# A change to a kernel

A Trainium2 kernel in raw Bass. Each change is traced through the code before it is run; then its result is given, and at the end why.

## The inputs

From the reference program:

~~~python
kernel_name = 'mk_metaformer_d4_conv_nchw96_r4_1760fa'
~~~

The reference program's inputs, by name, type and shape:

~~~text
x: float32 [16, 24, 56, 56]
L0_conv_w_qkv: float32 [24, 288]
L0_conv_pos_emb: float32 [169, 3]
L0_conv_w_out: float32 [96, 24]
L0_conv_b_out: float32 [24]
L0_ffn_W1: float32 [96, 24]
L0_ffn_b1: float32 [96]
L0_ffn_W2: float32 [24, 96]
L0_ffn_b2: float32 [24]
L1_conv_in_proj_w: float32 [96, 24]
L1_conv_conv2d_w: float32 [48, 1, 3, 3]
L1_conv_m_in_proj_w: float32 [96, 48]
L1_conv_m_conv1d_w: float32 [48, 1, 3]
L1_conv_m_conv1d_b: float32 [48]
L1_conv_m_x_proj_w: float32 [35, 48]
L1_conv_m_dt_proj_w: float32 [48, 3]
L1_conv_m_dt_proj_b: float32 [48]
L1_conv_m_A_log: float32 [48, 16]
L1_conv_m_D: float32 [48]
L1_conv_m_out_proj_w: float32 [48, 48]
L1_conv_out_proj_w: float32 [24, 48]
L1_ffn_W1: float32 [96, 24]
L1_ffn_b1: float32 [96]
L1_ffn_W2: float32 [24, 96]
L1_ffn_b2: float32 [24]
L2_conv_xw: float32 [64, 24]
L2_conv_xb: float32 [64]
L2_conv_bcw: float32 [128, 24]
L2_conv_bcb: float32 [128]
L2_conv_dw: float32 [64, 24]
L2_conv_db: float32 [64]
L2_conv_yw: float32 [64, 64]
L2_conv_yb: float32 [64]
L2_conv_mw: float32 [64, 256]
L2_conv_mb: float32 [64]
L2_conv_gw: float32 [64, 256]
L2_conv_gb: float32 [64]
L2_conv_ow: float32 [24, 64]
L2_conv_ob: float32 [24]
L2_ffn_W1: float32 [96, 24]
L2_ffn_b1: float32 [96]
L2_ffn_W2: float32 [24, 96]
L2_ffn_b2: float32 [24]
L3_conv_W_is: float32 [96, 24, 1, 3]
L3_conv_b_is: float32 [96]
L3_conv_W_ss: float32 [96, 24, 3]
L3_conv_b_ss: float32 [96]
L3_ffn_W1: float32 [96, 24]
L3_ffn_b1: float32 [96]
L3_ffn_W2: float32 [24, 96]
L3_ffn_b2: float32 [24]
~~~

## The kernel

This version passes the check below. Parts that the changes do not touch are left out, as marked.

~~~python
from contextlib import ExitStack
import numpy as np
import concourse.bass as bass
from concourse import mybir
F32 = mybir.dt.float32
BF16 = mybir.dt.bfloat16
F16 = mybir.dt.float16
E5M2 = mybir.dt.float8e5
U8 = mybir.dt.uint8
ALU = mybir.AluOpType
ACT = mybir.ActivationFunctionType
AX = mybir.AxisListType
P = 128
IMAGES = 16
C = 24
SIDE = 56
PIXELS = SIDE * SIDE
G = 4
J = IMAGES // G
ROWS = 7
N = ROWS * SIDE
K = PIXELS // N
CHUNKS = J * K
PAD = SIDE + 2
PADDED = PAD * PAD + 4
NP_ = ROWS * PAD
HID = 4 * C
BANK = 512
def reached(eng, sem, value):
    if isinstance(value, int) and value <= 0:
        return
    eng.wait_ge(sem, value)
# ... lines 33 to 41 left out
    def sem(self, name):
        handle = self.ctx.enter_context(self.nc.semaphore(f"{self.tag}_{name}"))
        self.numbers.append(handle.num)
        return handle
# ... lines 46 to 52 left out
def load_exp_and_ln(nc):
    nc.scalar.add_instruction(mybir.InstLoadActFuncSet(
        name=nc.get_next_instruction_name(), act_func_set_id=EXP_AND_LN))
# ... lines 56 to 60 left out
def load_silu(nc):
    nc.scalar.add_instruction(mybir.InstLoadActFuncSet(
        name=nc.get_next_instruction_name(), act_func_set_id=SILU))
# ... lines 64 to 74 left out
        self.weights_in = buf.sem("weights_in")
        self.prepared = buf.sem("prepared")
UNROLL = 4
AHEAD = 6
def feed_forward_phase(nc, x, mixed_dram, normed_dram, out_dram, w, st, layer, by_image=False):
    with ExitStack() as ctx:
        buf = Buffers(nc, ctx, f"f{layer + 1}")
# ... lines 82 to 134 left out
        with nc.Block() as block:
# ... lines 136 to 257 left out
            def _(act):
# ... lines 259 to 264 left out
                def inverse_deviation(s, name, base, eps, reader, c):
                    act.wait_ge(s["varied"], c + 1 + base)
                    act.activation(logvar[name][:], var[name][:, 0:N], ACT.Ln,
                                   bias=eps[:, 0:1]).then_inc(s["logged"], 1)
# ... lines 269 to 299 left out
            def _(pe):
# ... lines 301 to 332 left out
                def front(c):
# ... lines 334 to 353 left out
def first_norm_phase(nc, x, normed_dram, w):
    with ExitStack() as ctx:
        buf = Buffers(nc, ctx, "n0")
# ... lines 357 to 365 left out
        weights_in, edges, prepared = (buf.sem(n) for n in ("weights_in", "edges", "prepared"))
# ... lines 367 to 369 left out
        centred, squared, varied, logged, scaled, done = (buf.sem(n) for n in (
# ... lines 371 to 469 left out
def program(nc, w, out):
    with ExitStack() as ctx:
        buf = Buffers(nc, ctx, "all")
        x = buf.sbuf("x", [P, J * PIXELS])
        normed = nc.dram_tensor("normed", [IMAGES, C, PADDED], F32, kind="Internal").ap()
# ... lines 475 to 487 left out
WIN = 7
T = WIN * WIN
# ... lines 490 to 492 left out
HT = HEADS * T
def attention_phase(nc, w, x, normed, mixed):
    with ExitStack() as ctx:
        buf = Buffers(nc, ctx, "att")
# ... lines 497 to 523 left out
        weights_in = buf.sem("weights_in")
        set_up = buf.sem("set_up")
        folded = buf.sem("folded")
# ... lines 527 to 543 left out
        with nc.Block() as block:
            @block.sync
            def _(sp):
                for tile, name in ((wq, "att_wq"), (wk, "att_wk"), (wv, "att_wv"), (wo, "att_wo"),
                                   (b_out, "att_b"), (ident, "ident")):
                    sp.dma_start(tile[:], w[name]).then_inc(weights_in, 16)
                sp.wait_ge(set_up, 4)
                for p in range(2):
                    sp.dma_start(xw[p][32:32 + T], w["att_onehot"]).then_inc(weights_in, 16)
                    sp.dma_start(keys[p][32:32 + T], w["att_bias"]).then_inc(weights_in, 16)
# ... lines 554 to 561 left out
                sp.wait_ge(weights_in, 10 * 16)
# ... lines 563 to 565 left out
            def _(pool):
                pool.wait_ge(weights_in, 10 * 16)
# ... lines 568 to 580 left out
                def normalize(c, p):
                    pool.wait_ge(shared, c + 1)
                    pool.tensor_tensor(prob[p][:, :, 0:T], prob[p][:, :, 0:T],
                                       share[p][:].unsqueeze(2).to_broadcast(
                                           [P, PAIRS * HEADS, T]), ALU.mult).then_inc(normal, 1)
# ... lines 586 to 595 left out
            def _(pe):
                pe.wait_ge(weights_in, 10 * 16)
# ... lines 598 to 602 left out
                mm.then_inc(folded, 1)
# ... lines 604 to 661 left out
            def _(act):
# ... lines 663 to 676 left out
                def exponentials(c, p):
                    act.wait_ge(shifted, c + 1)
                    act.activation(prob[p][:, :, 0:T], prob[p][:, :, 0:T], ACT.Exp
                                   ).then_inc(exped, 1)
# ... lines 681 to 700 left out
            def _(dve):
# ... lines 702 to 710 left out
                dve.wait_ge(folded, 1)
# ... lines 712 to 719 left out
                def subtract_maximum(c, p):
# ... lines 721 to 728 left out
                    ).then_inc(shifted, 1)
# ... lines 730 to 733 left out
                def sums(c, p):
                    dve.wait_ge(exped, c + 1)
                    dve.tensor_reduce(total[p][:], prob[p][:, :, 0:T], AX.X, ALU.add
                                      ).then_inc(summed, 1)
                    dve.wait_ge(summed, c + 1)
                    dve.reciprocal(share[p][:], total[p][:]).then_inc(shared, 1)
                def finish(c, p, n_left):
                    dve.wait_ge(mixed_up, c + 1)
                    reached(dve, left[p], n_left * 16)
                    dve.tensor_scalar(
                        result[p][:].rearrange("c r (w s) -> c w r s", w=WINS),
                        ps_out[0:C, 0:N].rearrange("c (w r s) -> c w r s", w=WINS, r=WIN),
                        b_out[:, 0:1], None, ALU.add).then_inc(resulted, 1)
                dve.wait_ge(weights_in, 10 * 16)
# ... lines 748 to 757 left out
D = 2 * C
STATES = 16
DT_RANK = 3
SMALL = 2.0 ** -6
HALF = 64
MT = 8 * SIDE
STAGES = PIXELS // MT
DUOS = IMAGES // 2
ITEMS = STAGES * DUOS
DB = D // 8
PASSES = STAGES * DB
STEPS = PASSES * 8
TAP_N = 8 * PAD
TAPS_5, TAPS_4 = 5, 4
# ... lines 772 to 777 stand in the diff
        steps_d = nc.dram_tensor("dram_steps", [STAGES, IMAGES, D, 2, MT], F32, kind="Internal").ap()
        zs_d = nc.dram_tensor("dram_zs", [STAGES, IMAGES, D, MT], F32, kind="Internal").ap()
        ys_d = nc.dram_tensor("dram_ys", [STAGES, IMAGES, D, MT], F32, kind="Internal").ap()
        gs_d = nc.dram_tensor("dram_gs", [ITEMS, P, MT], F32, kind="Internal").ap()
        bc_d = nc.dram_tensor("dram_bc", [STAGES, IMAGES, 2 * STATES, MT], F32, kind="Internal").ap()
        win_5 = buf.sbuf("win_5", [TAPS_5 * C, 2, P])
        win_4 = buf.sbuf("win_4", [TAPS_4 * C, 2, P])
        win2 = buf.sbuf("win2", [P, 3, P])
        win_z = buf.sbuf("win_z", [P, P])
        w_dt = buf.sbuf("w_dt", [P, P])
        w_bc = buf.sbuf("w_bc", [P, HALF])
        w_mo = buf.sbuf("w_mo", [P, P])
        w_out = buf.sbuf("w_out", [P, HALF])
        wx_dt = buf.sbuf("wx_dt", [DT_RANK, D])
        wdt = buf.sbuf("wdt", [DT_RANK, D])
        ident = buf.sbuf("ident", [P, P])
        skips = buf.sbuf("skips", [P, DB, P])
        a_neg = buf.sbuf("a_neg", [P, DB * STATES])
        skip_col = buf.sbuf("skip_col", [P, DB])
        conv_b = buf.sbuf("conv_b", [P, 1])
        dt_b = buf.sbuf("dt_b", [P, 1])
        consts = buf.sbuf("consts", [P, 6])
        below, above, quad_b, quad_c, log_b, zero = (consts[:, i:i + 1] for i in range(6))
        bs = buf.sbuf("bs", [P, STATES, MT])
        cs = buf.sbuf("cs", [P, STATES, MT])
# ... lines 803 to 807 left out
        kept = buf.sbuf("kept", [P, DB * STATES])
        taps_5 = [[buf.sbuf(f"taps_5{p}{i}", [TAPS_5 * C, TAP_N]) for i in range(2)]
                  for p in range(2)]
        taps_4 = [[buf.sbuf(f"taps_4{p}{i}", [TAPS_4 * C, TAP_N]) for i in range(2)]
                  for p in range(2)]
        xg = [buf.sbuf(f"xg{p}", [P, 2 + MT]) for p in range(2)]
        tails = buf.sbuf("tails", [P, DUOS, 2])
# ... lines 815 to 817 left out
        bcs = buf.sbuf("bcs", [HALF, MT])
        dt = buf.sbuf("dt", [P, MT])
        mag = buf.sbuf("mag", [P, MT])
        rv = buf.sbuf("rv", [P, MT])
        ex = quad = buf.sbuf("ex", [P, MT])
        ln1 = buf.sbuf("ln1", [P, MT])
        es = buf.sbuf("es", [P, MT])
        yt = [buf.sbuf(f"yt{p}", [P, MT]) for p in range(2)]
        gt = [buf.sbuf(f"gt{p}", [P, MT]) for p in range(2)]
        yi = buf.sbuf("yi", [P, MT])
        res = [buf.sbuf(f"res{p}", [HALF, MT]) for p in range(2)]
        ps_a = buf.psum("ps_a", [P, BANK])
        ps_b = buf.psum("ps_b", [P, BANK])
        ps_c = buf.psum("ps_c", [P, BANK])
# ... lines 832 to 839 stand in the diff
        b_in = [buf.sem(f"b_in{g}") for g in range(4)]
        c_in = [buf.sem(f"c_in{g}") for g in range(4)]
        yg_in = [buf.sem(f"yg_in{p}") for p in range(2)]
        left = [buf.sem(f"left{p}") for p in range(2)]
        y_out = [buf.sem(f"y_out{p}") for p in range(2)]
        xm_out, zs_out, bc_out, dt_out = (buf.sem(n) for n in (
            "xm_out", "zs_out", "bc_out", "dt_out"))
        gs_out = [buf.sem(f"gs_out{p}") for p in range(2)]
        (front_a, front_b, conved, zeed, dted, bced, mixed_out, finished, skipped,
         accumulated) = (buf.sem(n) for n in (
             "front_a", "front_b", "conved", "zeed", "dted", "bced", "mixed_out", "finished",
             "skipped", "accumulated"))
        (silu_a, silu_b, silu_m, silu_z, absed, relued, exped, excess, lned, bc_copied, yi_copied,
# ... lines 853 to 863 stand in the diff
        def done(i):
# ... lines 865 to 894 stand in the diff
                        sp.dma_start(dram(s)[2 * q + i],
                                     tile[HALF * i:HALF * i + D, :]).then_inc(sem, 16)
                def store_xm(m):
                    sp.wait_ge(silu_m, m + 1)
# ... lines 899 to 908 left out
                def store_bc(m):
                    s, q = divmod(m, DUOS)
                    sp.wait_ge(bc_copied, m + 1)
                    sp.dma_start(bc_d[s, 2 * q:2 * q + 2].rearrange("i r n -> (i r) n"), bcs[:]).then_inc(bc_out, 16)
                def load_steps(p):
                    s, b = divmod(p, DB)
                    if b == 0:
                        sp.wait_ge(dt_out, 32 * DUOS * (s + 1))
                        sp.wait_ge(xm_out, 32 * DUOS * (s + 1))
# ... lines 918 to 921 left out
                def load_z(p):
                    s, b = divmod(p, DB)
                    if b == 0:
                        sp.wait_ge(zs_out, 32 * DUOS * (s + 1))
                    reached(sp, y_out[p % 2], 16 * (p // 2))
                    sp.dma_start(zy[p % 2][:], zs_d[s, :, 8 * b:8 * b + 8]).then_inc(zy_in[p % 2], 16)
                def load_rows(tile, s, row, sem):
# ... lines 929 to 931 left out
                def load_b(s, g):
                    if g == 0:
                        sp.wait_ge(bc_out, 16 * DUOS * (s + 1))
                    reached(sp, driven, 16 * DB * (s - 1) + 16 * (DB - 1) + 4 * g + 4)
                    load_rows(bs[:, 4 * g:4 * g + 4, :], s, 4 * g, b_in[g])
                def load_c(s, g):
                    reached(sp, weighed, 8 * DB * (s - 1) + 8 * (DB - 1) + 2 * g + 2)
                    load_rows(cs[:, 4 * g:4 * g + 4, :], s, STATES + 4 * g, c_in[g])
# ... lines 940 to 943 left out
                def load_gated(r):
                    s, q = divmod(r, DUOS)
                    if q == 0:
                        for p in range(2):
                            sp.wait_ge(y_out[p], 16 * (DB // 2) * (s + 1))
                        for p in range(2):
                            sp.wait_ge(gs_out[p], 8 * DUOS * (s + 1))
                    reached(sp, mixed_out, r - 1)
                    reached(sp, gated, r - 1)
                    for i in range(2):
                        sp.dma_start(yt[r % 2][HALF * i:HALF * i + D, :], ys_d[s, 2 * q + 1 - i]
                                     ).then_inc(yg_in[r % 2], 16)
                    sp.dma_start(gt[r % 2][:], gs_d[r]).then_inc(yg_in[r % 2], 16)
                def store_result(r):
                    s, q = divmod(r, DUOS)
                    sp.wait_ge(taken, r + 1)
# ... lines 960 to 979 stand in the diff
                        if k == 0 and previous is not None:
                            store_bc(previous)
                        if k == 1 and item(j - LAG + 1) is not None:
                            load_gated(j - LAG + 1)
                        if k == 3 and r_done is not None:
                            store_result(r_done)
                        if k == 3 and item(j + LEAD + 1) is not None:
                            load_taps(j + LEAD + 1)
                        if k == 4 and previous is not None:
                            store_dt(previous)
                        if k == 5 and inner is not None:
                            store_xm(inner)
# ... lines 992 to 1010 stand in the diff
                        mm = pe.matmul(ps[:, 0:MT], weights[:, i, :], rows[:, :, 0:SIDE],
                                       start=(part == 0), stop=(part == 1))
                    mm.then_inc((front_a, front_b)[i], 1)
                def convolve(m):
                    pe.wait_ge(silu_b, m + 1)
                    pe.wait_ge(carried, 2 * m + 2)
                    reached(pe, bc_copied, m)
                    for tap in range(3):
                        mm = pe.matmul(ps_c[:, 0:MT], win2[:, tap, :], xg[m % 2][:, tap:tap + MT],
                                       start=(tap == 0), stop=(tap == 2))
# ... lines 1021 to 1025 left out
                def project_dt(m):
                    pe.wait_ge(silu_m, m + 1)
                    pe.wait_ge(silu_b, min(m + 2, ITEMS))
                    pe.matmul(ps_b[:, 0:MT], w_dt[:], xm[:], start=True, stop=True
                              ).then_inc(dted, 1)
                def project_bc(m):
                    pe.matmul(ps_c[0:HALF, 0:MT], w_bc[:], xm[:], start=True, stop=True
                              ).then_inc(bced, 1)
# ... lines 1034 to 1057 left out
                for j in range(FIRST, LAST):
                    front, inner, r = item(j + LEAD), item(j + LEAD - 1), item(j - LAG)
                    for k in range(6):
                        t = 6 * j + k - 1
                        if k == 3 and inner is not None:
                            reached(pe, taken, done(j - LAG))
                            convolve(inner)
                            project_z(inner)
# ... lines 1066 to 1070 left out
                            out_outer(j - LAG - 1, j + LEAD - 1)
                        if k == 1 and front is not None:
                            reached(pe, silu_a, front)
                            reached(pe, silu_z, done(front - 1))
                            reached(pe, yi_copied, done(j - LAG))
# ... lines 1076 to 1083 stand in the diff
                        if k == 4 and r is not None:
# ... lines 1085 to 1096 stand in the diff
                        reached(act, zeed, m - 1)
                        reached(act, gs_out[m % 2], 16 * (m // 2))
                    ps = (ps_a, ps_b)[i]
                    mine, other = (slice(0, HALF), slice(HALF, P)) if i == 0 else (
                        slice(HALF, P), slice(0, HALF))
# ... lines 1102 to 1104 left out
                def activate_inner(m):
                    act.wait_ge(conved, m + 1)
                    reached(act, xm_out, 32 * m)
                    reached(act, bced, m)
                    act.activation(xm[:], ps_c[:, 0:MT], ACT.Silu, bias=conv_b[:, 0:1]
                                   ).then_inc(silu_m, 1)
                def activate_z(m):
                    act.wait_ge(zeed, m + 1)
                    reached(act, zs_out, 32 * m)
                    act.activation(zs[:], ps_a[:, 0:MT], ACT.Silu).then_inc(silu_z, 1)
                def step_logs(m):
# ... lines 1116 to 1129 stand in the diff
                def shift_log(m):
                    act.wait_ge(lned, m + 1)
                    act.activation(ln1[:], ln1[:], ACT.Identity, bias=log_b).then_inc(shifted, 1)
                def copy_bc(m):
                    act.wait_ge(bced, m + 1)
                    reached(act, bc_out, 16 * m)
                    act.activation(bcs[:], ps_c[0:HALF, 0:MT], ACT.Copy).then_inc(bc_copied, 1)
                def quadratic(m):
                    act.wait_ge(clipped, m + 1)
                    act.activation(quad[:], es[:], ACT.Square, bias=quad_b, scale=3.0 ** -0.5
                                   ).then_inc(squared, 1)
                    act.wait_ge(squared, m + 1)
                    act.activation(quad[:], quad[:], ACT.Identity, bias=quad_c).then_inc(quads, 1)
# ... lines 1143 to 1146 left out
                def take_result(r):
                    act.wait_ge(finished, r + 1)
                    reached(act, left[r % 2], 32 * (r // 2))
                    act.activation(res[r % 2][:], ps_c[0:HALF, 0:MT], ACT.Copy).then_inc(taken, 1)
                def decay(t):
# ... lines 1152 to 1155 left out
                    for i in range(2):
                        at = p % DB * STATES + 2 * pair + i
                        act.activation(a[t % 3][:, i, :], ft[p % 2][:, 0, :], ACT.Exp,
                                       scale=a_neg[:, at:at + 1]).then_inc(decays, 1)
                def save(t):
                    p, pair = divmod(t, 8)
                    at = p % DB * STATES + 2 * pair - 2
                    row = (2 * t - 2) % 8
                    act.wait_ge(scanned, 2 * t + 2)
                    act.activation(kept[:, at:at + 4], h[:, row:row + 4, MT - 1], ACT.Copy
                                   ).then_inc(saved, 1)
                for j in range(FIRST, LAST):
                    front, inner, r = item(j + LEAD), item(j + LEAD - 1), item(j - LAG)
                    previous = item(j + LEAD - 2)
                    for k in range(6):
                        t = 6 * j + k + 2
                        if 0 <= t < STEPS:
# ... lines 1173 to 1184 stand in the diff
                            if 0 <= t - 2 < STEPS:
                                save(t - 2)
# ... lines 1187 to 1202 stand in the diff
                n_made = [0]
                def made(ins):
# ... lines 1205 to 1223 stand in the diff
                for b in range(DB):
                    made(dve.tensor_scalar(skips[:, b, :], ident[:], skip_col[:, b:b + 1], None,
                                           ALU.mult))
                dve.wait_ge(exp_a, 1)
                made(dve.tensor_scalar(a_neg[:], a_neg[:], -1.0, None, ALU.mult))
# ... lines 1229 to 1235 stand in the diff
                dve.wait_ge(prepared, n_prep)
                def make_u(p):
                    dve.wait_ge(ft_in[p % 2], 16 * (p // 2 + 1))
                    reached(dve, driven, 16 * p)
                    dve.tensor_tensor(ps_u[:, 0:MT], ft[p % 2][:, 0, :], ft[p % 2][:, 1, :],
                                      ALU.mult).then_inc(u_made, 1)
                def drive(t, i):
                    p, pair = divmod(t, 8)
# ... lines 1244 to 1249 left out
                    dve.tensor_tensor(dbx[:, i, 0:MT], ps_u[:, 0:MT], bs[:, 2 * pair + i, :],
                                      ALU.mult).then_inc(driven, 1)
                def scan(t, i):
                    p, pair = divmod(t, 8)
                    n = 2 * t + i
                    at = p % DB * STATES + 2 * pair + i
# ... lines 1256 to 1261 left out
                    dve.tensor_tensor_scan(h[:, n % 8, :], a[t % 3][:, i, :], dbx[:, i, 0:MT],
                                           kept[:, at:at + 1], ALU.mult, ALU.add
                                           ).then_inc(scanned, 1)
                def times_z(p):
                    dve.wait_ge(accumulated, 8 * (p + 1))
# ... lines 1267 to 1272 stand in the diff
                    if t < STEPS:
                        drive(t, 0)
                        drive(t, 1)
                        scan(t, 0)
                    if t % 8 == 7 and p + 1 < PASSES:
                        make_u(p + 1)
                    if t % 8 == 3 and p > 0:
                        times_z(p - 1)
                    if t < STEPS:
# ... lines 1282 to 1288 stand in the diff
                    reached(pool, accumulated, t - 1)
                    if pair % 2 == 0:
                        pool.wait_ge(c_in[pair // 2], 16 * (p // DB + 1))
                    row = 2 * t % 8
                    pool.tensor_tensor(hc[t % 2][:], h[:, row:row + 2, :],
                                       cs[:, 2 * pair:2 * pair + 2, :], ALU.mult
                                       ).then_inc(weighed, 1)
                def carry(m):
                    q = m % DUOS
                    pool.wait_ge(silu_b, m + 1)
                    pool.tensor_copy(xg[m % 2][:, 0:2], tails[:, q, :]).then_inc(carried, 1)
                    pool.wait_ge(carried, 2 * m + 1)
                    pool.tensor_copy(tails[:, q, :], xg[m % 2][:, MT:MT + 2]).then_inc(carried, 1)
                def clip(m):
                    pool.wait_ge(exped, m + 1)
# ... lines 1304 to 1310 stand in the diff
                    pool.tensor_tensor(es[:], es[:], rv[:], ALU.add).then_inc(summed, 1)
                def step_size(m):
                    pool.wait_ge(shifted, m + 1)
                    pool.wait_ge(summed, m + 1)
                    reached(pool, dt_out, 32 * m)
                    pool.tensor_tensor(dt[:], ln1[:], es[:], ALU.add).then_inc(dts, 1)
                def times_gate(r):
                    pool.wait_ge(yi_copied, r + 1)
                    pool.wait_ge(yg_in[r % 2], 48 * (r // 2 + 1))
                    pool.tensor_tensor(yi[:], yi[:], gt[r % 2][:], ALU.mult).then_inc(gated, 1)
                for j in range(FIRST, LAST):
                    front, inner = item(j + LEAD), item(j + LEAD - 1)
                    previous = item(j + LEAD - 2)
# ... lines 1324 to 1341 left out
BY_ROW, FORWARD = (0, 2), (0, 1)
ORDER = (0, 2, 1, 3)
def four_scan_phase(nc, w, x, normed, mixed):
    with ExitStack() as ctx:
        buf = Buffers(nc, ctx, "scan")
# ... lines 1347 to 1361 left out
        cs = buf.sbuf("cs", [P, 2 * PIXELS])
# ... lines 1363 to 1365 left out
        zero = buf.sbuf("zero", [P, 1])
# ... lines 1367 to 1373 left out
        weights_in, prepared, folded = (buf.sem(n) for n in ("weights_in", "prepared", "folded"))
# ... lines 1375 to 1383 left out
        def done(c, per_chunk=1):
            return (c + 3) * per_chunk
        def stages(eng, slot, tail):
            def stage(f, b, half):
                first = b is not None and isinstance(b, int) and b == 0
# ... lines 1389 to 1401 left out
        def in_order(tile, half, d, k):
            image = ring(tile, half)
            at = k if d in FORWARD else K - 1 - k
# ... lines 1405 to 1407 left out
        def scan_order(name, half, d, k):
            at = k if d in FORWARD else K - 1 - k
# ... lines 1410 to 1414 left out
        with nc.Block() as block:
            @block.sync
            def _(sp):
                for tile, name in ((w_in, "ss_w_in"), (yw, "ss_yw"),
# ... lines 1419 to 1421 left out
                    sp.dma_start(tile[:], w[name]).then_inc(weights_in, 16)
                sp.wait_ge(prepared, 1)
                for p in range(2):
                    for image in range(2):
                        row = 32 * image + C
                        sp.dma_start(xin[p][row:row + 1], w["ss_ones"]
                                     ).then_inc(weights_in, 16)
# ... lines 1429 to 1439 left out
                sp.wait_ge(weights_in, 11 * 16)
                sp.wait_ge(left, 2 * 16 * pairs * K)
            @block.tensor
            def _(pe):
                pe.wait_ge(weights_in, 11 * 16)
# ... lines 1445 to 1452 left out
                mm.then_inc(folded, 1)
# ... lines 1454 to 1459 left out
                def slot(f, b, half, k, p, has_tail):
                    if f is not None:
                        c = f * K + k
                        pe.wait_ge(loaded[p], f * (K * 16) + (k // 2 * 32 + 32))
                        for i, read, count in (
                                (DELTA, sided, done(c - 1, 4) - 1), (U, multiplied, done(c - 1)),
                                (C_, sided, done(c - 1, 4)), (B_, fronted, done(c - 1))):
                            pe.wait_ge(read, count)
# ... lines 1468 to 1483 left out
            def _(act):
                act.wait_ge(weights_in, 11 * 16)
                act.wait_ge(prepared, 2)
                def open_gate(c, p):
                    act.wait_ge(merged, done(c))
                    act.wait_ge(gated, done(c - 1))
                    act.activation(gate[IMAGE_0], ps_merged[0][IMAGE_1, 0:N], ACT.Sigmoid,
                                   bias=merge_b[IMAGE_1, 1:2])
                    act.activation(gate[IMAGE_1], ps_merged[1][IMAGE_0, 0:N], ACT.Sigmoid,
                                   bias=merge_b[IMAGE_0, 1:2]).then_inc(sigmoided, 1)
                def store(c, p):
                    act.wait_ge(outed, done(c))
                    reached(act, left, c * 32)
                    act.activation(result[:], ps_out[0:LAT, 0:N], ACT.Identity,
                                   bias=b_out[:, 0:1]).then_inc(resulted, 1)
                    act.wait_ge(resulted, c + 1)
                    for image in range(2):
                        act.dma_start(mixed[c + image * (pairs * K)],
                                      result[32 * image:32 * image + C]).then_inc(left, 16)
# ... lines 1503 to 1510 left out
                def slot(f, b, half, k, p, has_tail):
# ... lines 1512 to 1517 left out
                    if f is not None:
                        c = f * K + k
                        at = slice(k * N, (k + 1) * N)
# ... lines 1521 to 1538 left out
            def _(dve):
# ... lines 1540 to 1545 left out
                dve.memset(zero[:], 0.0).then_inc(prepared, 1)
# ... lines 1547 to 1630 left out
HALF_LANES = P // 2
LOADED = ((0, 10), (10, 30), (30, PAD))
def row_lstm_phase(nc, w, x, normed, mixed):
    with ExitStack() as ctx:
        buf = Buffers(nc, ctx, "lstm")
# ... lines 1636 to 1638 left out
        bias = buf.sbuf("bias", [P, 2])
# ... lines 1640 to 1647 left out
        kept = [buf.sbuf(f"kept{p}", [P, J, SIDE]) for p in range(2)]
# ... lines 1649 to 1651 left out
        x_weights_in, h_weights_in, biases_in, prepared, zeroed, stored, stored_last = (
            buf.sem(n) for n in ("x_weights_in", "h_weights_in", "biases_in", "prepared",
                                 "zeroed", "stored",
                                 "stored_last"))
        rows_in = [buf.sem(f"rows_in{part}") for part in range(len(LOADED))]
        summed, opens, tanhed, outputs, kepts, addeds, cells, squasheds, hidden = (
            buf.sem(n) for n in ("summed", "opens", "tanhed", "outputs", "kepts", "addeds",
                                 "cells", "squasheds", "hidden"))
        W = J * SIDE
        FORGET_INPUT, NEW_OUTPUT = 0, 1
        NEW, OUTPUT = 0, 1
# ... lines 1663 to 1669 left out
        def load_rows(eng, part):
            first, end = LOADED[part]
            at = slice(first * PAD, end * PAD)
# ... lines 1673 to 1692 left out
        with nc.Block() as block:
# ... lines 1694 to 1716 left out
            def _(pe):
# ... lines 1718 to 1731 left out
                def row(y, p):
# ... lines 1733 to 1750 left out
            def _(act):
# ... lines 1752 to 1754 left out
                def row(y, p):
# ... lines 1756 to 1762 left out
                    for half, lanes in enumerate(LANES):
                        act.activation(new[p][LANES[1 - half]].rearrange("c j q -> c (j q)"),
                                       ps[p][lanes, NEW_OUTPUT, half, 0:W], ACT.Tanh,
                                       bias=bias[lanes, NEW:NEW + 1]).then_inc(tanhed, 1)
                    for half, lanes in enumerate(LANES):
                        other = LANES[1 - half]
                        op = act.activation(output[p][lanes].rearrange("c j q -> c (j q)"),
                                            ps[p][other, NEW_OUTPUT, half, 0:W], ACT.Sigmoid,
                                            bias=bias[other, OUTPUT:OUTPUT + 1])
# ... lines 1772 to 1779 left out
            def _(dve):
# ... lines 1781 to 1788 left out
                def row(y, p):
# ... lines 1790 to 1813 left out
def laid_out(a):
# ... lines 1815 to 1831 left out
    w.update(ff_w1=ff_w1, ff_w2=ff_w2, ff_b1=ff_b1, ff_b2=ff_b2)
# ... lines 1833 to 1836 left out
    at = np.array([[r, s] for r in range(WIN) for s in range(WIN)])
    dist = at[None] - at[:, None] + WIN - 1
    index = dist[:, :, 0] * (2 * WIN - 1) + dist[:, :, 1]
    bias = a["L0_conv_pos_emb"][index].transpose(0, 2, 1).reshape(T, 1, HT)
# ... lines 1841 to 1848 left out
def mamba_layout(a, w):
# ... lines 1850 to 1852 left out
    tap = np.ones((9, C, 2, P), f)
# ... lines 1854 to 1862 left out
    inner, conv1 = a["L1_conv_m_in_proj_w"], a["L1_conv_m_conv1d_w"].reshape(D, 3)
    xp = a["L1_conv_m_x_proj_w"]
    win2, tap1 = np.zeros((P, 3, P), f), np.ones((P, 3, P), f)
    win_z, w_bc = np.zeros((P, P), f), np.zeros((P, HALF), f)
    w_mo, w_out = np.zeros((P, P), f), np.zeros((P, HALF), f)
    conv_b, dt_b = np.zeros((P, 1), f), np.zeros((P, 1), f)
    for i in range(2):
        at = slice(HALF * i, HALF * i + D)
# ... lines 1871 to 1878 left out
        dt_b[at, 0] = a["L1_conv_m_dt_proj_b"]
# ... lines 1880 to 1914 left out
    for q, (gate, pair, shifted) in enumerate(((0, 0, 0), (1, 0, 1), (3, 1, 0), (2, 1, 1))):
# ... lines 1916 to 1946 left out
~~~

## The check

Each version is built for the chip and then run in the instruction-level simulator with its race detector on. The run must end, and the outputs must be finite and agree with the reference within bounds. A version can fail by a data race, a semaphore race, a deadlock, NaN or inf, wrong values, a read of memory that it has not written, or a refusal by the build. The simulator fills memory that was never written with NaN and refuses most reads of bytes that still belong to an earlier tile.

## Change 1, to the kernel above

~~~diff
--- before.py
+++ after.py
@@ -772,6 +772,7 @@
 LEAD = 11
 LAG = 10
 FIRST, LAST = -LEAD, ITEMS + LAG + 1
+ALONE = 9
 def mamba_phase(nc, w, x, normed, mixed):
     with ExitStack() as ctx:
         buf = Buffers(nc, ctx, "mam")
@@ -832,8 +833,8 @@
         ps_u = buf.psum("ps_u", [P, BANK])
         ps_y = [buf.psum(f"ps_y{p}", [P, BANK]) for p in range(2)]
         dbx = buf.psum("dbx", [P, 2, BANK])
-        (weights_in, folded, logged0, exp_a, prep, prepared) = (buf.sem(n) for n in (
-            "weights_in", "folded", "logged0", "exp_a", "prep", "prepared"))
+        (win_in, weights_in, folded, logged0, exp_a, prep, prepared) = (buf.sem(n) for n in (
+            "win_in", "weights_in", "folded", "logged0", "exp_a", "prep", "prepared"))
         taps_in = [buf.sem(f"taps_in{p}") for p in range(2)]
         ft_in = [buf.sem(f"ft_in{p}") for p in range(2)]
         zy_in = [buf.sem(f"zy_in{p}") for p in range(2)]
@@ -853,11 +854,13 @@
          squared, quads, taken, decays, shifted) = (buf.sem(n) for n in (
              "silu_a", "silu_b", "silu_m", "silu_z", "absed", "relued", "exped", "excess", "lned",
              "bc_copied", "yi_copied", "squared", "quads", "taken", "decays", "shifted"))
+        added_one = buf.sem("added_one")
         driven, scanned, u_made, zed, dts, saved = (buf.sem(n) for n in (
             "driven", "scanned", "u_made", "zed", "dts", "saved"))
         weighed, carried, clipped, sers, summed, gated = (buf.sem(n) for n in (
             "weighed", "carried", "clipped", "sers", "summed", "gated"))
-        n_loads = 15
+        n_loads = 11
+        n_win = 2
         n_prep = 12 + DB
         def item(i):
             return i if 0 <= i < ITEMS else None
@@ -865,30 +868,37 @@
             return min(max(i, 0), ITEMS)
         def columns(stage):
             return slice(stage * MT, stage * MT + MT)
+        def tap_rows(first, count, s, image):
+            at = (8 * s + first // 3) * PAD + first % 3
+            return bass.AP(normed.tensor, normed.offset + image * C * PADDED + at,
+                           [[1, count], [PADDED, C], [1, TAP_N]])
+        def bring_taps(eng, m):
+            s, q = divmod(m, DUOS)
+            for i in range(2):
+                for tile, row, first, count in ((taps_5, 0, 0, 3), (taps_5, 3, 3, 2),
+                                                (taps_4, 0, 5, 1), (taps_4, 1, 6, 3)):
+                    eng.dma_start(tile[m % 2][i][C * row:C * (row + count), :],
+                                  tap_rows(first, count, s, 2 * q + i)
+                                  ).then_inc(taps_in[m % 2], 16)
         with nc.Block() as block:
             @block.sync
             def _(sp):
-                for tile, name in ((win_5, "mb_win_5"), (bs[0:TAPS_5 * C, 0:1, 0:2 * P], "mb_tap_5"),
-                                   (win_4, "mb_win_4"), (bs[0:TAPS_4 * C, 1:2, 0:2 * P], "mb_tap_4"),
-                                   (win2, "mb_win2"), (cs[:, 0:1, 0:384], "mb_tap1"),
+                for tile, name in ((win_5[:], "mb_win_5"),
+                                   (bs[0:TAPS_5 * C, 0:1, 0:2 * P], "mb_tap_5"),
+                                   (win_4[:], "mb_win_4"),
+                                   (bs[0:TAPS_4 * C, 1:2, 0:2 * P], "mb_tap_4")):
+                    sp.dma_start(tile, w[name]).then_inc(win_in, 16)
+                for tile, name in ((win2, "mb_win2"), (cs[:, 0:1, 0:384], "mb_tap1"),
                                    (win_z, "mb_win_z"), (w_bc, "mb_w_bc"), (wx_dt, "mb_wx_dt"),
                                    (wdt, "mb_wdt"), (a_neg, "mb_a_log"), (skip_col, "mb_skip"),
                                    (w_mo, "mb_w_mo"), (w_out, "mb_w_out"), (ident, "ident")):
-                    sp.dma_start(tile if name in ("mb_tap_5", "mb_tap_4", "mb_tap1") else tile[:], w[name]
+                    sp.dma_start(tile if name == "mb_tap1" else tile[:], w[name]
                                  ).then_inc(weights_in, 16)
                 sp.dma_start(conv_b[:], w["mb_conv_b"]).then_inc(weights_in, 16)
                 sp.dma_start(dt_b[:], w["mb_dt_b"]).then_inc(weights_in, 16)
                 def load_taps(m):
-                    s, q = divmod(m, DUOS)
                     reached(sp, front_b, m - 1)
-                    for i in range(2):
-                        for tap in range(TAPS_5 + TAPS_4):
-                            at = (8 * s + tap // 3) * PAD + tap % 3
-                            tile, row = ((taps_5, tap) if tap < TAPS_5
-                                         else (taps_4, tap - TAPS_5))
-                            sp.dma_start(tile[m % 2][i][C * row:C * row + C, :],
-                                         normed[2 * q + i, :, at:at + TAP_N]
-                                         ).then_inc(taps_in[m % 2], 16)
+                    bring_taps(sp, m)
                 def keep_rows(dram, tile, m, sem):
                     s, q = divmod(m, DUOS)
                     for i in range(2):
@@ -960,20 +970,26 @@
                     for i in range(2):
                         sp.dma_start(mixed[2 * q + 1 - i, :, columns(s)],
                                      res[r % 2][32 * i:32 * i + C, :]).then_inc(left[r % 2], 16)
-                load_taps(0)
-                sp.wait_ge(prepared, n_prep)
                 for j in range(FIRST, LAST):
                     front, inner, r = item(j + LEAD), item(j + LEAD - 1), item(j - LAG)
                     previous, r_done = item(j + LEAD - 2), item(j - LAG - 1)
+                    if j == FIRST + 2:
+                        sp.wait_ge(prepared, n_prep)
                     for k in range(6):
                         t = 6 * j + k
                         if t % 8 == 1 and 0 <= t // 8 + 1 < PASSES:
                             load_steps(t // 8 + 1)
                         if t % 8 == 4 and 0 <= t // 8 < PASSES:
                             load_z(t // 8)
-                        if (t + 6) % 48 in (0, 2, 4, 6) and 0 <= (t + 6) // 48 < STAGES:
+                        if j == -2 and k == 2:
+                            for g in range(4):
+                                load_b(0, g)
+                        if j == -1 and k == 0:
+                            for g in range(4):
+                                load_c(0, g)
+                        if (t + 6) % 48 in (0, 2, 4, 6) and 0 < (t + 6) // 48 < STAGES:
                             load_b((t + 6) // 48, (t + 6) % 48 // 2)
-                        if (t + 5) % 48 in (0, 2, 4, 6) and 0 <= (t + 5) // 48 < STAGES:
+                        if (t + 5) % 48 in (0, 2, 4, 6) and 0 < (t + 5) // 48 < STAGES:
                             load_c((t + 5) // 48, (t + 5) % 48 // 2)
                         if t % 8 == 4 and 0 <= t // 8 - 1 < PASSES:
                             store_y(t // 8 - 1)
@@ -992,19 +1008,20 @@
                             store_zs(inner)
                         if k == 5 and front is not None:
                             store_gs(front)
-                sp.wait_ge(weights_in, (n_loads + 2) * 16)
                 for p in range(2):
                     sp.wait_ge(left[p], 32 * ITEMS // 2)
             @block.tensor
             def _(pe):
-                pe.wait_ge(weights_in, (n_loads + 2) * 16)
-                pe.matmul(ps_u[0:D, 0:D], wx_dt[:], wdt[:], start=True, stop=True)
-                pe.matmul(ps_u[HALF:HALF + D, 0:D], wx_dt[:], wdt[:], start=True, stop=True
-                          ).then_inc(folded, 1)
-                pe.wait_ge(prepared, n_prep)
+                pe.wait_ge(prepared, n_win)
+                def fold():
+                    pe.wait_ge(weights_in, (n_loads + 2) * 16)
+                    pe.matmul(ps_u[0:D, 0:D], wx_dt[:], wdt[:], start=True, stop=True)
+                    pe.matmul(ps_u[HALF:HALF + D, 0:D], wx_dt[:], wdt[:], start=True, stop=True
+                              ).then_inc(folded, 1)
+                    pe.wait_ge(prepared, n_prep)
                 def project(m, i):
                     if i == 0:
-                        pe.wait_ge(taps_in[m % 2], 288 * (m // 2 + 1))
+                        pe.wait_ge(taps_in[m % 2], 128 * (m // 2 + 1))
                     ps = (ps_a, ps_b)[i]
                     for part, (tile, weights) in enumerate(((taps_5, win_5), (taps_4, win_4))):
                         rows = tile[m % 2][i][:].rearrange("c (r q) -> c r q", q=PAD)
@@ -1076,8 +1093,11 @@
                             project(front, 0)
                         if k == 2 and front is not None:
                             reached(pe, silu_b, front)
+                            reached(pe, absed, done(front - 1))
                             reached(pe, relued, done(front - 1))
                             project(front, 1)
+                        if k == 2 and front == 0:
+                            fold()
                         if k == 4 and inner is not None:
                             project_dt(inner)
                             project_bc(inner)
@@ -1085,12 +1105,15 @@
                             out_inner(r, j + LEAD - 1)
             @block.scalar
             def _(act):
-                load_exp_and_ln(nc)
-                act.wait_ge(weights_in, (n_loads + 2) * 16)
-                act.activation(a_neg[:], a_neg[:], ACT.Exp).then_inc(exp_a, 1)
-                act.wait_ge(prep, 1)
-                act.activation(log_b, zero, ACT.Ln, bias=above).then_inc(logged0, 1)
-                act.wait_ge(prepared, n_prep)
+                bring_taps(act, 0)
+                load_silu(nc)
+                def prepare():
+                    load_exp_and_ln(nc)
+                    act.wait_ge(weights_in, (n_loads + 2) * 16)
+                    act.activation(a_neg[:], a_neg[:], ACT.Exp).then_inc(exp_a, 1)
+                    act.wait_ge(prep, 1)
+                    act.activation(log_b, zero, ACT.Ln, bias=above).then_inc(logged0, 1)
+                    act.wait_ge(prepared, n_prep)
                 def gate_image(m, i):
                     act.wait_ge((front_a, front_b)[i], m + 1)
                     if i == 0:
@@ -1116,14 +1139,16 @@
                     act.wait_ge(dted, m + 1)
                     act.activation(mag[:], ps_b[:, 0:MT], ACT.Abs, bias=dt_b[:, 0:1]
                                    ).then_inc(absed, 1)
-                    reached(act, summed, m)
-                    act.activation(rv[:], ps_b[:, 0:MT], ACT.Relu, bias=dt_b[:, 0:1]
-                                   ).then_inc(relued, 1)
+                    if m >= ALONE:
+                        reached(act, summed, m)
+                        act.activation(rv[:], ps_b[:, 0:MT], ACT.Relu, bias=dt_b[:, 0:1]
+                                       ).then_inc(relued, 1)
                     act.wait_ge(absed, m + 1)
                     reached(act, sers, m)
                     act.activation(ex[:], mag[:], ACT.Exp, scale=-1.0).then_inc(exped, 1)
-                    act.wait_ge(exped, m + 1)
-                    act.activation(mag[:], ex[:], ACT.Relu, bias=below).then_inc(excess, 1)
+                    if m >= ALONE:
+                        act.wait_ge(exped, m + 1)
+                        act.activation(mag[:], ex[:], ACT.Relu, bias=below).then_inc(excess, 1)
                     act.wait_ge(excess, m + 1)
                     reached(act, dts, m)
                     act.activation(ln1[:], mag[:], ACT.Ln, bias=above).then_inc(lned, 1)
@@ -1173,12 +1198,13 @@
                             decay(t)
                         if k in (0, 2) and 0 <= t - 3 < STEPS:
                             save(t - 3)
-                        if k == 1 and previous is not None:
+                        if k == 1 and previous is not None and previous >= ALONE:
                             quadratic(previous)
                         if k == 2 and item(j - LAG - 1) is not None:
                             take_result(j - LAG - 1)
                         if k == 3 and (front is not None or inner is not None):
-                            load_silu(nc)
+                            if front != 0:
+                                load_silu(nc)
                             if front is not None:
                                 gate_image(front, 0)
                                 gate_image(front, 1)
@@ -1187,16 +1213,19 @@
                             if inner is not None:
                                 activate_inner(inner)
                                 activate_z(inner)
-                            load_exp_and_ln(nc)
+                            if front == 0:
+                                prepare()
+                            else:
+                                load_exp_and_ln(nc)
                         elif k == 3 and 0 <= t - 2 < STEPS:
                             save(t - 2)
                         if k == 4 and inner is not None:
                             step_logs(inner)
-                        if k == 5 and inner is not None:
+                        if k == 5 and inner is not None and inner >= ALONE:
                             copy_bc(inner)
                         if k == 5 and r is not None:
                             copy_inner(r)
-                        if k == 5 and inner is not None:
+                        if k == 5 and inner is not None and inner >= ALONE:
                             shift_log(inner)
             @block.vector
             def _(dve):
@@ -1205,19 +1234,21 @@
                     n_made[0] += 1
                     ins.then_inc(prepared, 1)
                     return n_made[0]
+                dve.wait_ge(win_in, 4 * 16)
+                for weights, tap in ((win_5, bs[0:TAPS_5 * C, 0, 0:2 * P]),
+                                     (win_4, bs[0:TAPS_4 * C, 1, 0:2 * P])):
+                    flat = weights[:].rearrange("c i m -> c (i m)")
+                    made(dve.tensor_tensor(flat, flat, tap, ALU.mult))
                 dve.memset(below, -SMALL)
                 dve.memset(above, 1.0 + SMALL)
                 dve.memset(quad_b, -(3.0 ** 0.5) / 4)
                 dve.memset(quad_c, 13.0 / 16)
                 dve.memset(zero, 0.0).then_inc(prep, 1)
+                made(dve.memset(tails[:], 0.0))
                 made(dve.memset(w_dt[:], 0.0))
-                for tile in (tails, kept, yt[0], yt[1]):
+                for tile in (kept, yt[0], yt[1]):
                     made(dve.memset(tile[:], 0.0))
                 dve.wait_ge(weights_in, (n_loads + 2) * 16)
-                for weights, tap in ((win_5, bs[0:TAPS_5 * C, 0, 0:2 * P]),
-                                     (win_4, bs[0:TAPS_4 * C, 1, 0:2 * P])):
-                    flat = weights[:].rearrange("c i m -> c (i m)")
-                    made(dve.tensor_tensor(flat, flat, tap, ALU.mult))
                 made(dve.tensor_tensor(win2[:].rearrange("c t m -> c (t m)"),
                                        win2[:].rearrange("c t m -> c (t m)"), cs[:, 0, 0:384],
                                        ALU.mult))
@@ -1229,7 +1260,7 @@
                 dve.wait_ge(logged0, 1)
                 made(dve.tensor_scalar(log_b, log_b, -1.0, None, ALU.mult))
                 dve.wait_ge(folded, 1)
-                dve.wait_ge(prepared, 1)
+                dve.wait_ge(prepared, n_win + 2)
                 made(dve.tensor_copy(w_dt[0:D, 0:D], ps_u[0:D, 0:D]))
                 made(dve.tensor_copy(w_dt[HALF:HALF + D, HALF:HALF + D],
                                      ps_u[HALF:HALF + D, 0:D]))
@@ -1267,6 +1298,37 @@
                     dve.wait_ge(zy_in[p % 2], 16 * (p // 2 + 1))
                     dve.tensor_tensor(zy[p % 2][:], ps_y[p % 2][:, 0:MT], zy[p % 2][:], ALU.mult
                                       ).then_inc(zed, 1)
+                def positive(m):
+                    dve.wait_ge(dted, m + 1)
+                    reached(dve, summed, m)
+                    dve.tensor_scalar(rv[:], ps_b[:, 0:MT], dt_b[:, 0:1], 0.0, ALU.add, ALU.max
+                                      ).then_inc(relued, 1)
+                def exceed(m):
+                    dve.wait_ge(exped, m + 1)
+                    dve.tensor_scalar(mag[:], ex[:], -SMALL, 0.0, ALU.add, ALU.max
+                                      ).then_inc(excess, 1)
+                def copy_rows(m):
+                    dve.wait_ge(bced, m + 1)
+                    reached(dve, bc_out, 16 * m)
+                    dve.tensor_copy(bcs[:], ps_c[0:HALF, 0:MT]).then_inc(bc_copied, 1)
+                def polynomial(m):
+                    dve.wait_ge(clipped, m + 1)
+                    dve.wait_ge(excess, m + 1)
+                    dve.tensor_scalar(quad[:], es[:], 1.0 / 3, -0.5, ALU.mult, ALU.add
+                                      ).then_inc(squared, 1)
+                    dve.wait_ge(squared, m + 1)
+                    dve.tensor_tensor(quad[:], quad[:], es[:], ALU.mult).then_inc(quads, 1)
+                    dve.wait_ge(quads, m + 1)
+                    dve.tensor_scalar(quad[:], quad[:], 1.0, None, ALU.add).then_inc(added_one, 1)
+                def shift(m):
+                    dve.wait_ge(lned, m + 1)
+                    dve.tensor_scalar(ln1[:], ln1[:], log_b, None, ALU.add).then_inc(shifted, 1)
+                for m in range(ALONE):
+                    positive(m)
+                    exceed(m)
+                    copy_rows(m)
+                    polynomial(m)
+                    shift(m)
                 make_u(0)
                 for t in range(STEPS + 4):
                     p = t // 8
@@ -1282,7 +1344,7 @@
                         scan(t, 1)
             @block.gpsimd
             def _(pool):
-                pool.wait_ge(prepared, n_prep)
+                pool.wait_ge(prepared, n_win + 1)
                 def weigh(t):
                     p, pair = divmod(t, 8)
                     pool.wait_ge(scanned, 2 * t + 2)
@@ -1304,7 +1366,10 @@
                     reached(pool, dts, m)
                     pool.tensor_scalar(es[:], ex[:], SMALL, None, ALU.min).then_inc(clipped, 1)
                 def series(m):
-                    pool.wait_ge(quads, m + 1)
+                    if m < ALONE:
+                        pool.wait_ge(added_one, m + 1)
+                    else:
+                        pool.wait_ge(quads, m + 1)
                     pool.tensor_tensor(es[:], quad[:], es[:], ALU.mult).then_inc(sers, 1)
                 def add_positive(m):
                     pool.wait_ge(sers, m + 1)
~~~

### Trace

1. Hunks in order.
- `ALONE = 9`; new semaphores `win_in`, `added_one`; `n_loads` 15 to 11, `n_win = 2`.
- `tap_rows`/`bring_taps`: 4 hand-built DMAs per image instead of 9, on `taps_in`.
- SP: four loads move to `win_in`; `load_taps(0)` goes; `prepared` wait moves to `j == FIRST + 2`; stage-0 `load_b`/`load_c` move earlier; final `weights_in` wait removed.
- PE: starts on `prepared >= 2`; `fold()` deferred to item 0; `taps_in` 288 to 128; new `absed` wait.
- ACT: issues `bring_taps(act, 0)`; `prepare()` deferred; Relu, excess, `quadratic`, `copy_bc`, `shift_log` skipped for m < 9.
- DVE: set-up reordered; new `positive`, `exceed`, `copy_rows`, `polynomial`, `shift` for m < 9. They touch `ps_b`, `ps_c`, `rv`, `mag`, `quad`, `ln1`, `bcs`.
- Pool: starts on `prepared >= 3`; `series` waits on `added_one`.

2. Constants: MT = 448, STAGES = 7, DUOS = 8, ITEMS = 56, DB = 6, n_prep = 18, FIRST = -11. `taps_in`: 4 × 2 × 16 = 128 per item, as the wait expects. `weights_in`: 11 listed tiles + 2 = 13 = `n_loads + 2`. `win_in`: 4 × 16. `made` count: 2 products, `tails` (3), `w_dt` (4), 3 memsets (7), `win2` (8), left-out lines, 6 skips, `a_neg`, `log_b`, 2 copies. That gives 8 + 10 = 18, and no `made` is added or removed. So `n_win + 1` = 3 is `tails` and `n_win + 2` = 4 is the `w_dt` memset.

3. `tap_rows`: group (first 3, count 2) gives at = (8s+1)·58, taps 3 and 4, rows 72..120. Group (5, 1) gives (8s+1)·58 + 2, rows 0..24 of `taps_4`. Group (6, 3) gives (8s+2)·58, rows 24..96. Order is tap, channel, as in the old rows. Last read at s = 6: 50·58 + 2 + 464 = 3366 ≤ PADDED 3368. The overlap is on the DRAM source only; each destination element is named once.

4. Early start. PE's `project(0, ·)` needs `win_5`, `win_4` (prepared 2) and taps. ACT's `gate_image(0, ·)` runs before `prepare()`; its Silu lines are left out. Pool's `carry(0)` reads `tails`, covered by `prepared >= 3`; its main loop is left out. Cycle test: `fold` matmuls need only `weights_in`; DVE needs `folded`, `exp_a`, `logged0`; ACT reaches `prepare` after `front_b` = 1, which PE posts before `fold`. The chain has no loop. SP first writes `bs`/`cs` at j = -2 and -1, after its wait at j = -9.

5. `positive(m)` against ACT's Abs. ACT in `step_logs(m)`: `act.wait_ge(dted, m + 1)`, then `act.activation(mag[:], ps_b[:, 0:MT], ACT.Abs, ...)`. DVE: `dve.wait_ge(dted, m + 1)`, `reached(dve, summed, m)`, then `tensor_scalar(rv[:], ps_b[:, 0:MT], ...)`. At m = 0, `reached` with 0 emits nothing. Both reads hang on `dted >= 1`. Does anything order them? `positive` does not wait on `absed`, and Abs does not wait on `relued`. For m ≥ 1, `summed >= m` follows `relued` of item m-1, which orders only the previous item. Both read the whole of `ps_b`, one bank of 512 fp32, all four quadrants. The Trainium skill, "PSUM — Partial Sum Buffer", states that two engines on one bank × quadrant at once raise a collision, ScalarE read against VectorE read included, whatever the columns. Before the change both reads were on ACT. The PE wait `reached(pe, absed, done(front - 1))` protects the next write of `ps_b`, not the two readers from each other. The pair is unordered at m = 0, j = -10, k = 4, and on each m up to 8.

6. `copy_rows(m)` reads `ps_c[0:HALF]` after `bced >= m+1`. ACT's `activate_inner(m)` read precedes `project_dt(m)` through `silu_m`, and `project_bc(m)` follows it on PE. The next writer `convolve(m+1)` waits `bc_copied >= m+1`. `take_result` starts at j = 11, well after item 8. This bank is guarded.

7. `exceed(m)` writes `mag` after `exped >= m+1`, the completion of the Exp that reads `mag`. ACT's Ln waits `excess >= m+1`. Abs(m+1) rewrites `mag` after Ln(m) on ACT. For m < 9 no wait on `lned` is printed between them, but `dted(m+1)` needs `silu_m(m+1)`, which is issued on ACT after Ln(m) and increments on completion. The skill page above gives ScalarE's queue as strict FIFO, which makes this plausible as an order.

8. `polynomial(m)` writes `quad`, alias of `ex`. Readers of `ex`: `clip` (`clipped >= m+1`) and `exceed` (`excess >= m+1`), both waited. Exp(m+1) waits `sers >= m+1`. Values: (e/3 − 1/2)·e + 1, against the old (e/√3 − √3/4)² + 13/16 = e²/3 − e/2 + 3/16 + 13/16. They are equal. `shift` adds `log_b`, negated before `prepared` = 18, which DVE waits on. `positive` is max(x + b, 0) and `exceed` is max(ex − SMALL, 0), matching the Relus.

9. Handover at m = 9. Semaphores `relued`, `excess`, `bc_copied`, `squared`, `quads`, `shifted` get 9 increments from DVE and then the rest from ACT. Can ACT's increment pass DVE's ninth?
- `relued`: `summed >= 9` comes first.
- `excess`: Ln(8) waited `excess >= 9`.
- `bc_copied`: `bc_out >= 144`.
- `squared`, `quads`: Exp(9) waited `sers >= 9`, behind `added_one` 9.
- `shifted`: Ln(9) waits `dts >= 9`.

Each handover is ordered.

10. Deadlock from DVE finishing items 0..8 before `make_u(0)`? ACT's `decay(0)` comes at t = 6j + k + 2 = 0, j = -1, k = 4, before `step_logs(9)`. `step_logs(8)` is at j = -2, k = 4, ahead of it. `decay(0)` needs `load_steps(0)` (SP, t = -7: j = -2, k = 5), which waits `dt_out >= 256`; `store_dt(7)` is at j = -2, k = 4. `load_b(0, 0)` at j = -2, k = 2 waits `bc_out >= 128`; `store_bc(7)` is at j = -2, k = 0. `shift(8)` needs only Ln(8). `series(8)` on Pool sits in the left-out loop. DVE's chain for item m (`clipped`, `lned`, `bced`) waits on nothing from the scan in the printed lines.

11. Removed final `weights_in` wait: PE, ACT and DVE still wait for the full 208, so completion is observed.

12. Weighing. Counts, tap addresses, values and handovers close. The one open fault is step 5: ACT's Abs and DVE's `positive` read bank `ps_b` on the same trigger with no semaphore between them. It is present in the semaphore graph on every schedule from item 0. The same-engine rewrite of `mag` in step 7 is a lesser possibility of the same class. The forecast is a PSUM bank conflict at `ps_b`.

Verdict before the run: it fails with a data race (chance of passing: 17 in 100).

### Result

The version failed with a data race.

~~~text
PsumBankConflict: PSUM bank conflict (core 0): Activation READ(mam_ps_b) and the earlier DVE READ(mam_ps_b) both use PSUM bank 1, partitions 0-31, and nothing orders them: the earlier instruction is DVE instruction #1183 and engine Activation is only synchronized with DVE instructions through #1182.
Prior Instruction I-11615 : DVE TensorScalarPtr wait:S[mam_dted]>=1 out=[dt.float32@mam_rv_set:[[448, 128], [1, 448]]] in=[dt.float32@mam_ps_b_set:[[512, 128], [1, 448]], dt.float32@mam_dt_b_set:[[1, 128], [1, 1]], 0] op0=AluOpType.add reverse0=False op1=AluOpType.max reverse1=False apply_transpose=False is_tensor_scalar_addr=False is_scalar_tensor_tensor=False is_tensor_tensor_scan=False negate_second_output=False  update:S[mam_relued]++1
Current Instruction I-7883 : ACT Activation wait:S[mam_dted]>=1 out=[dt.float32@mam_mag_set:[[448, 128], [1, 448]]] in=[dt.float32@mam_ps_b_set:[[512, 128], [1, 448]], dt.float32@mam_dt_b_set:[[1, 128], [1, 1]], 1, 0] func=ActivationFunctionType.Abs  update:S[mam_absed]++1
~~~

## Trying a fix

Step 5 found this fault: I-11615 is `positive(0)` reading `mam_ps_b` on DVE, I-7883 is ACT's Abs, both at `mam_dted >= 1`, in bank 1, partitions 0-31. The repair must order the two readers; a wait on `absed` in `positive` does it for all nine items.

~~~diff
--- before.py
+++ after.py
@@ -1301,4 +1301,5 @@
                 def positive(m):
                     dve.wait_ge(dted, m + 1)
+                    dve.wait_ge(absed, m + 1)
                     reached(dve, summed, m)
                     dve.tensor_scalar(rv[:], ps_b[:, 0:MT], dt_b[:, 0:1], 0.0, ALU.add, ALU.max
~~~

DVE's read of `ps_b` now starts after Abs(m) completes, and PE already waits for `absed` and `relued` before the next write of that bank. Abs(m) waits only for `dted`, so the new wait closes no cycle, and no count changes. `ps_c` is guarded by `bced` and `bc_copied`. The remaining risk is a second fault hidden by this early stop, likely in Pool's left-out loop or in the early start. Chance of passing: 84 in 100.

The patched version passed the check.

The run confirms that the missing order between the two readers of `ps_b` was the fault; the patched version was not run on a chip. The new wait cures it. It also makes the `dted` wait above it redundant, since Abs itself waits for that count. A wait on `relued` before the Abs for `m < ALONE` would give the opposite order.

## Why change 1 failed

Two engines may not touch one PSUM bank × quadrant unordered, even when both only read. The check applies this rule, and the Trainium skill, "PSUM — Partial Sum Buffer", states it. Before the change both reads stood on ScalarE. A chip would be harmed when the two reads overlap (not run): that page reports error status 1004 and mostly wrong data for colliding readers.

The trace in hindsight. Step 5 decided it, and its verdict held. Three details in the trace are wrong, and none touches the verdict. Step 2 counts left-out lines in the `made` list, but VectorE's set-up is printed in full, and 8 + 6 + 1 + 1 + 2 = 18 matches `12 + DB` without them. Step 4 says that SP first writes `bs` and `cs` at j = -2 and -1, but the set-up loads of `mb_tap_5`, `mb_tap_4` and `mb_tap1` write them earlier; the wait on `prepared` at j = -9 covers those. Step 5 says that both read the whole of `ps_b`, but each reads 448 of its 512 columns, on all 128 partitions. Step 4 rested on left-out Silu lines, and steps 4 and 10 on Pool's left-out loop. Step 7's doubt, the Abs rewriting `mag` after the Ln, concerns lines that the patched version keeps unchanged. The race detector accepts them; on a chip this is not run.

To carry over. When an access to PSUM moves between ScalarE and VectorE, check that semaphores, directly or through a chain, order it against every access of another engine to the same bank × quadrant, reads included. A shared wait on the producing matmul does not order two readers, and they collide when they overlap in time.
